# A change to a kernel

A Trainium2 kernel in raw Bass. Each change is traced through the code before it is run; then its result is given, and at the end why.

## The inputs

The reference program's inputs, by name, type and shape:

~~~text
x: float32 [8, 512, 256]
fside_16xSxS_0: float32 [16, 512, 512]
cond_64: float32 [8, 64]
mask_BxS_bk0: bool [8, 512]
L0_cond_g_in: float32 [256]
L0_cond_null_attn_bias: float32 [16]
L0_cond_Wq: float32 [256, 1024]
L0_cond_Wkv: float32 [256, 128]
L0_cond_Wo: float32 [1024, 256]
L0_cond_g_out: float32 [256]
L0_ffn_weight: float32 [256, 256]
L0_ffn_gate_w: float32 [8, 256]
L0_ffn_lora_U: float32 [8, 16, 256]
L0_ffn_lora_V: float32 [8, 256, 16]
~~~

## The kernel

This version passes the check below. Parts that the changes do not touch are left out, as marked.

~~~python
from contextlib import ExitStack
import concourse.bass as bass
from concourse import mybir
ALU = mybir.AluOpType
ACT = mybir.ActivationFunctionType
AX = mybir.AxisListType
F32 = mybir.dt.float32
BF16 = mybir.dt.bfloat16
U8 = mybir.dt.uint8
I32 = mybir.dt.int32
P = 128
B, N, D = 8, 512, 256
H, DH = 16, 64
INNER = H * DH
DC = D // P
MC = INNER // P
QT = N // P
E, R = 8, 16
EPS = 1e-5
SCALE = DH ** -0.5
FAR = 1e30
FW = D + E * R + E
PART = 4
class Layout:
    def __init__(self, late):
        self.late = late
        self.rounds = 1 if late else B
        self.preps = 2 if late else 1
        self.tiles = PART * self.preps
        self.nk = [P if late else P * (t + 1) for t in range(self.tiles)]
        self.k0 = [P * (t % PART) if late else 0 for t in range(self.tiles)]
        self.units = []
        for t in range(self.tiles):
            per = {P: 4, 2 * P: 2}.get(self.nk[t], 1)
            self.units += [(t, h, per) for h in range(0, H, per)]
        self.nu = len(self.units)
        self.first_side = 1 if late else 0
        self.sides = self.tiles + self.first_side
# ... lines 39 to 45 stand in the diff
        for t in range(-self.first_side, self.tiles):
            self.put(u1[t], TILE_STAGES, t, 0)
        self.pairs = []
        for k, batch in enumerate(self.batches):
            self.put(u1[batch[-1]], BATCH_STAGES, batch[-1], k)
# ... lines 51 to 56 left out
        self.f_uses = [x for _, x in self.order if x[0] in ("ffn", "lora")]
    def put(self, start, stages, t, k):
        for lag, name in stages:
            pieces = self.side.setdefault(start + lag, [])
            pieces.append((name, t, k))
# ... lines 62 to 71 stand in the diff
    ctx = ExitStack()
    with ctx:
        def sb(name, shape, dt=F32):
            return ctx.enter_context(nc.sbuf_tensor(name, shape, dt))
        def bank(name):
            return ctx.enter_context(nc.psum_tensor(name, [P, 512], F32))
        def sem(name):
            return ctx.enter_context(nc.semaphore(name))
        x_all = sb("x_all", [P, B, QT, D])
        ident = sb("ident", [P, P])
        wq = sb("wq", [P, DC, INNER])
        wkk = sb("wkk", [P, DC, P])
        wvn = sb("wvn", [P, DC, DH + H])
# ... lines 85 to 87 left out
        g_in = sb("g_in", [P, DC])
        g_out = sb("g_out", [P, DC])
        null_k = sb("null_k", [P, DH])
        null_v = sb("null_v", [P, DH])
        null_vt = sb("null_vt", [P, 1])
        null_ctx = sb("null_ctx", [P, P])
# ... lines 94 to 107 stand in the diff
        attn_t = sb("attn_t", [P, MC, P])
        xt = sb("xt", [P, D])
        xt_t = sb("xt_t", [P, DC, P])
        tg = sb("tg", [P, PART, E * R])
        tg_t = sb("tg_t", [P, PART, P])
        lora_in = sb("lora_in", [P, PART, FW - D])
        stat = sb("stat", [P, 2 * PART, 6])
        mv = sb("mv", [P, 2 * PART, 2])
        rstd = sb("rstd", [P, 2 * PART])
        half = sb("half", [P, 2 * PART])
# ... lines 118 to 123 left out
        flag_f = sb("flag_f", [P, 1])
        flag = sb("flag", [P, 1], I32)
# ... lines 126 to 129 left out
        bias_all = [big[:, s:s + H * P * (j + 1)].rearrange("p (h k) -> p h k", h=H)
                    for j, s in enumerate(starts)]
        o = [0]
        def carve(n):
            o[0] += n
            return big[:, o[0] - n:o[0]]
        bias_late = carve(H * P).rearrange("p (h k) -> p h k", h=H)
# ... lines 137 to 139 left out
        lora_in_late = carve(PART * (FW - D)).rearrange("p (j n) -> p j n", j=PART)
        w_raw = carve(2 * D).rearrange("p (o d) -> p o d", o=2)
        u_raw = carve(D)
        gate_raw = carve(D)
# ... lines 144 to 152 stand in the diff
        x_bank = bank("x_bank")
        o_bank = bank("o_bank")
# ... lines 155 to 168 stand in the diff
            return r * per + n
        def held(eng, r):
            if not isinstance(r, int):
                eng.sem_inc(s["wait_taken"], 1)
        def q_of(p):
            return q_late if p else q_all
        def xn_of(L, t):
            return xn_late[:, t - PART, :] if t >= PART else xn[:, t, :]
        def lora_in_of(L, t0, n):
            if t0 >= PART:
                return lora_in_late[:, t0 - PART:t0 - PART + n, :]
            return lora_in[:, max(t0, 0):max(t0, 0) + n, :]
        def x_use(L, piece):
            return L.x_uses.index(piece)
        def f_use(L, piece):
            return L.f_uses.index(piece)
        def kt_of(p):
# ... lines 186 to 211 stand in the diff
            for c in range(2):
# ... lines 213 to 219 stand in the diff
            eng.wait_ge(s["ident_zero"], 1)
            g.affine_select(out=ident[:, :], in_=ident[:, :], compare_op=ALU.not_equal, fill=1.0, base=0,
                            pattern=[[-1, P]], channel_multiplier=1).then_inc(s["ident_ready"], 1)
            g.memset(pick[:, :], 0.0)
            g.memset(half[:, :], -0.5)
            g.memset(kt_all[:, :, :], 0.0)
# ... lines 226 to 232 stand in the diff
                                null_k[:, None, :].to_broadcast((P, H, DH)), ALU.mult).then_inc(s["wqk_ready"], 1)
            eng.wait_ge(s["bias_neg"], 1)
            g.affine_select(out=bias_late, in_=bias_late, compare_op=ALU.is_ge, fill=FAR, base=0,
                            pattern=[[0, H], [-1, P]], channel_multiplier=1).then_inc(s["bias_ready"], 1)
        def pool_general_bias(eng):
            for j in range(QT):
                eng.wait_ge(s["bias_neg"], 2 + j)
# ... lines 240 to 250 stand in the diff
                    if name == "den":
                        eng.wait_ge(s["p0n_done"], at(r, 2 * L.tiles, i + 1))
                        g.tensor_tensor(null_part[:, hf, :].rearrange("p (h e) -> p h e", h=8),
                                        small[:, 3, hf, :].unsqueeze(2).to_broadcast((P, 8, DH)),
                                        null_v[:, None, :].to_broadcast((P, 8, DH)), ALU.mult).then_inc(s["null_part_done"], 1)
                    if name == "ctx":
                        eng.wait_ge(s["null_part_done"], at(r, 2 * L.tiles, i + 1))
                        eng.wait_ge(s["attn_mul_done"], at(r, 2 * L.tiles, i + 1))
                        g.tensor_tensor(attn[:, hf, :], attn[:, hf, :], null_part[:, hf, :], ALU.add).then_inc(s["attn_done"], 1)
                    if name == "stat":
# ... lines 261 to 297 stand in the diff
            eng.wait_ge(s["vcat_ps"], 1)
# ... lines 299 to 336 stand in the diff
                if n < L.nu:
                    t, h0, per = L.units[n]
                    nk = L.nk[t]
                    if n >= 3:
# ... lines 341 to 352 stand in the diff
                            op1=ALU.min, accum_out=neg_max[:, t % 2, h:h + 1])
                    last.then_inc(s["scores_done"], 1)
                for name, t, hf in L.at(n):
                    i, k, piece = 2 * t + hf, t + L.first_side, (name, t, hf)
                    hs = slice(8 * hf, 8 * hf + 8)
                    if name == "delta":
                        eng.wait_ge(s["scores_done"], at(r, L.nu, L.last_unit[t, hf] + 1))
                        v.tensor_tensor(small[:, 0, hf, :], neg_max[:, t % 2, hs], ns_all[:, t // PART, t % PART, hs],
                                        ALU.subtract).then_inc(s["delta_done"], 1)
# ... lines 362 to 376 left out
                    if name == "stat":
# ... lines 378 to 382 left out
                        eng.wait_ge(s["omv_done"], at(r, L.sides, k + 1))
                        v.tensor_scalar(omv[:, 1:2], omv[:, 1:2], EPS, None, ALU.add).then_inc(s["ovar_done"], 1)
                    if name == "norm":
                        eng.wait_ge(s["orstd_done"], at(r, L.sides, k + 1))
                        v.tensor_scalar(xt[:, :], o_bank[:, 0:D], omv[:, 0:1], orstd[:, 0:1],
                                        ALU.subtract, ALU.mult).then_inc(s["xt_done"], 1)
# ... lines 389 to 407 stand in the diff
                                        ALU.subtract).then_inc(s["gsub_done"], 1)
                    if name == "gate":
                        eng.wait_ge(s["gexp_done"], at(r, len(L.batches), hf + 1))
                        v.tensor_reduce(gate_1[:, 1, 0:nt], gate_s[:, 1, 0:nt, :], axis=AX.X, op=ALU.add).then_inc(s["gsum_done"], 1)
                        eng.wait_ge(s["gsum_done"], at(r, len(L.batches), hf + 1))
                        v.reciprocal(gate_1[:, 2, 0:nt], gate_1[:, 1, 0:nt]).then_inc(s["grec_done"], 1)
                        eng.wait_ge(s["grec_done"], at(r, len(L.batches), hf + 1))
                        v.tensor_tensor(gate_s[:, 0, 0:nt, :], gate_s[:, 1, 0:nt, :], wide[:, 2].to_broadcast((P, nt, E)),
                                        ALU.mult).then_inc(s["gate_done"], 1)
                        eng.wait_ge(s["gate_done"], at(r, len(L.batches), hf + 1))
                        for b in range(nt):
                            last = v.tensor_tensor(tg[:, b, :].rearrange("p (e q) -> p e q", e=E),
                                                   lin[:, b, 0:E * R].rearrange("p (e q) -> p e q", e=E),
                                                   gate_s[:, 0, b, :].unsqueeze(2).to_broadcast((P, E, R)), ALU.mult)
                        last.then_inc(s["tg_done"], 1)
# ... lines 423 to 429 stand in the diff
                            row = y_null[:, None, :]
# ... lines 431 to 436 stand in the diff
                eng.wait_ge(s["xnt_ps"], at(r, 2 * L.preps, 2 * p + 2))
                a.activation(xn_t[:, 1, :], xn_banks[1][:, :], ACT.Copy).then_inc(s["xnt_act"], 1)
                eng.wait_ge(s["k_ps"], at(r, L.preps, p + 1))
                a.activation(kt_of(p)[0:DH, 0, :], c_bank[0][0:DH, :], ACT.Copy)
                a.activation(kt_of(p)[DH:P, 1, :], c_bank[0][DH:P, :], ACT.Copy).then_inc(s["kt_done"], 1)
                for m in range(0, MC, 2):
                    eng.wait_ge(s["q_ps"], at(r, MC * L.preps, MC * p + m + 1))
                    a.activation(q_of(p)[:, m, :], q_banks[m % 4][:, :], ACT.Copy).then_inc(s["q_act"], 1)
            for n in range(L.steps):
# ... lines 446 to 452 left out
                if n < L.nu:
                    t, h0, per = L.units[n]
                    nk = L.nk[t]
# ... lines 456 to 462 left out
                for name, t, hf in L.at(n):
# ... lines 464 to 471 left out
                    if name in ("turn", "xtt", "tgt"):
# ... lines 473 to 475 left out
                        elif name == "xtt":
                            to, w = xt_t[:, :, :], DC
                        else:
                            w = len(L.batches[hf])
                            to = tg_t[:, 0:w, :]
# ... lines 481 to 487 stand in the diff
                for o2 in range(2):
                    pe.transpose(bk[:, o2 * P:(o2 + 1) * P], w_raw[:, o2, cols], ident[:, :])
                pe.transpose(bk[:, D:D + P], u_raw[:, cols], ident[:, :])
                pe.transpose(bk[:, D + P:FW], gate_raw[0:E, cols], ident[0:E, 0:E]).then_inc(s[f"ffn_ps{c}"], 1)
            eng.wait_ge(s["wcat_ready"], 1)
            pe.transpose(o_bank[:, 0:P], v_raw[:, 0, :], ident[:, :])
# ... lines 494 to 501 stand in the diff
                    for j in range(PART):
                        if c == 0:
                            eng.wait_ge(s["xn_done"], at(r, L.tiles, PART * p + j + 1))
                        last = pe.transpose(xn_banks[c][:, j * P:(j + 1) * P], xn_of(L, PART * p + j)[:, c * P:(c + 1) * P], ident[:, :])
                    last.then_inc(s["xnt_ps"], 1)
                eng.wait_ge(s["xnt_dve"], at(r, L.preps, p + 1))
                eng.wait_ge(s["xnt_act"], at(r, L.preps, p + 1))
# ... lines 509 to 515 left out
                for m in range(MC):
                    if first and p == 0 and m == 0:
                        eng.wait_ge(s["wq_scaled"], DC)
                    if m >= 4 or p:
                        eng.wait_ge(s["q_dve" if m % 2 else "q_act"], at(r, 4 * L.preps, 4 * p + m // 2 - 1))
                    for c in range(DC):
                        last = pe.matmul(q_banks[m % 4][:, :], wq[:, c, m * P:(m + 1) * P], xn_t[:, c, :],
# ... lines 523 to 528 stand in the diff
                for j in range(PART):
                    for c in range(DC):
                        last = pe.matmul(c_bank[1][:, j * (DH + H):(j + 1) * (DH + H)], xn_t[:, c, j * P:(j + 1) * P],
                                         wvn[:, c, :], start=(c == 0), stop=(c == DC - 1))
                last.then_inc(s["v_ps"], 1)
        def pe_round(eng, L, r, first):
            pe = nc.tensor
            eng.wait_ge(s["q_act"], at(r, 4 * L.preps, 4 * L.preps))
            eng.wait_ge(s["q_dve"], at(r, 4 * L.preps, 4 * L.preps))
# ... lines 538 to 544 stand in the diff
                eng.wait_ge(s["wcat_ready"], 2)
                eng.wait_ge(s["wo_in"], 16)
            def free_x(piece):
                if x_use(L, piece):
                    eng.wait_ge(s["x_read"], at(r, len(L.x_uses), x_use(L, piece)))
            def free_f(piece):
                if f_use(L, piece):
                    eng.wait_ge(s["f_read"], at(r, len(L.f_uses), f_use(L, piece)))
            for n in range(L.steps):
                if n < L.nu:
                    t, h0, per = L.units[n]
                    nk, k0, p, j = L.nk[t], L.k0[t], t // PART, t % PART
# ... lines 557 to 567 stand in the diff
                    else:
# ... lines 569 to 575 stand in the diff
                    t, h0, per = L.units[u]
                    if u >= 1:
                        eng.wait_ge(s["probs_t_done"], at(r, L.nu, u))
                    eng.wait_ge(s["exp_done"], at(r, L.nu, u + 1))
# ... lines 580 to 582 left out
                if 3 <= n < L.nu + 3:
                    u = n - 3
                    t, h0, per = L.units[u]
# ... lines 586 to 596 left out
                for name, t, hf in L.at(n):
# ... lines 598 to 600 left out
                        eng.wait_ge(s["attn_done"], at(r, 2 * L.tiles, i + 1))
# ... lines 602 to 631 left out
                    if name == "lora":
                        kb, pair = L.pairs[hf]
                        free_f(piece)
                        eng.wait_ge(s["x_read"], at(r, len(L.x_uses), x_use(L, ("tgt", t, kb)) + 1))
                        for b, tile in enumerate(pair):
                            last = pe.matmul(f_bank[:, b * D:(b + 1) * D], tg_t[:, L.batches[kb].index(tile), :], vcat[:, :],
# ... lines 638 to 659 stand in the diff
                eng.wait_ge(s["f_read"], at(r, len(L.f_uses), f_use(L, (name, t, hf)) + 1))
                t0, nt = L.pairs[hf][1][0], len(L.pairs[hf][1])
                if L.late:
                    eng.dma_start(out_d[t0:t0 + nt, (QT - 1) * P:, :].rearrange("t p d -> p t d"),
                                  x_all[:, t0:t0 + nt, QT - 1, :]).then_inc(s["stored"], 16)
                else:
                    rows = out_d[bass.ds(r, 1), t0 * P:(t0 + nt) * P, :]
                    eng.dma_start(rows.rearrange("a (t p) d -> p (a t) d", p=P),
                                  x_all[:, r, t0:t0 + nt, :]).then_inc(s["stored"], 16)
        def paths(eng, late, general, body, finish=lambda L: None):
# ... lines 670 to 677 stand in the diff
                body(ALL, 0, True)
                with eng.Fori(1, B) as r:
                    body(ALL, r, False)
                finish(ALL)
        def nothing():
            pass
        @block.sync
# ... lines 685 to 708 stand in the diff
        "L0_cond_Wkv", "L0_cond_Wo", "L0_cond_g_out", "L0_ffn_weight", "L0_ffn_gate_w", "L0_ffn_lora_U",
        "L0_ffn_lora_V"]
def kernel(**inputs):
    import numpy as np
# ... lines 713 to 725 left out
~~~

## The check

Each version is built for the chip and then run in the instruction-level simulator with its race detector on. The run must end, and the outputs must be finite and agree with the reference within bounds. A version can fail by a data race, a semaphore race, a deadlock, NaN or inf, wrong values, a read of memory that it has not written, or a refusal by the build. The simulator fills memory that was never written with NaN and refuses most reads of bytes that still belong to an earlier tile. The race detector takes semaphore waits and drains, with what follows from them, as order. Queue order serves between TensorE's matmuls and transposes, except in the row-tile case below; on another engine it does not order a compute instruction's write after an earlier compute instruction's read, whatever the distance. It also counts as data races, when nothing orders them, two engines on one PSUM bank and 32-partition quadrant, reads included; two matmuls from different row tiles of one tiling mode into one bank and quadrant; and two Pool instructions in which different Q7 cores both read or both write the same 16 partitions, the cores being counted from each operand's start partition. A wait on an engine's compute instruction covers its earlier compute instructions. Most reads of SBUF or PSUM bytes last written under another tensor's name are refused, padding included.

## Change 1, to the kernel above

~~~diff
--- before.py
+++ after.py
@@ -39,7 +39,7 @@
         self.batches = [[-1], [0, 1, 2, 3], [4, 5], [6, 7]] if late else [[0, 1, 2, 3]]
         self.last_unit = {(t, h // 8): u for u, (t, h, _) in enumerate(self.units)}
         self.side = {}
-        u1 = {-1: -6, **{t: self.last_unit[t, 1] for t in range(self.tiles)}}
+        u1 = {-1: -7, **{t: self.last_unit[t, 1] for t in range(self.tiles)}}
         for t in range(self.tiles):
             for hf in range(2):
                 self.put(self.last_unit[t, hf], HALF_STAGES, t, hf)
@@ -62,10 +62,10 @@
             pieces.sort(key=lambda x: (x[1], STAGE_ORDER.index(x[0]), x[2]))
     def at(self, n):
         return self.side.get(n, ())
-HALF_STAGES = ((0, "delta"), (1, "p0"), (2, "den"), (4, "ctx"), (5, "turn"))
-TILE_STAGES = ((6, "out"), (7, "stat"), (8, "norm"), (9, "xtt"), (10, "ffn"), (11, "base"))
-BATCH_STAGES = ((12, "gmax"), (13, "gexp"), (14, "gate"), (15, "tgt"))
-PAIR_STAGES = ((16, "lora"), (17, "fin"))
+HALF_STAGES = ((0, "delta"), (1, "p0"), (2, "den"), (4, "ctx"), (6, "turn"))
+TILE_STAGES = ((7, "out"), (8, "stat"), (9, "norm"), (10, "xtt"), (11, "ffn"), (12, "base"))
+BATCH_STAGES = ((13, "gmax"), (14, "gexp"), (15, "gate"), (16, "tgt"))
+PAIR_STAGES = ((17, "lora"), (18, "fin"))
 STAGE_ORDER = [name for stages in (HALF_STAGES, TILE_STAGES, BATCH_STAGES, PAIR_STAGES) for _, name in stages]
 def attention_ffn(nc, x_d, bias_d, cond_d, mask_d, g_in_d, nb_d, wq_d, wkv_d, wo_d, g_out_d,
                   w_d, gate_d, u_d, v_d, out_d):
@@ -94,14 +94,17 @@
         null_bias = sb("null_bias", [P, H])
         y_null = sb("y_null", [P, D])
         pick = sb("pick", [P, P], BF16)
-        mask_far = sb("mask_far", [P, B, N], BF16)
-        xn = sb("xn", [P, PART, D])
+        mask_room = sb("mask_room", [P, B * N // 2])
+        mask_far = mask_room[:, :].bitcast(BF16).rearrange("p (b n) -> p b n", b=B)
+        mask_late = mask_room[:, 0:B * P].rearrange("p (b n) -> p b n", b=B)
+        mask_row = sb("mask_row", [1, B, N], U8)
         xn_t = sb("xn_t", [P, DC, N])
         q_all = sb("q_all", [P, MC, N])
         kt_all = sb("kt_all", [P, 2, N])
         v_all = sb("v_all", [P, 2, PART, DH])
         ns_all = sb("ns_all", [P, 2, PART, H])
         probs = sb("probs", [P, 3, 512])
+        xn = probs[:, 0:2, :].rearrange("p a (j d) -> p (a j) d", d=D)
         probs_t = sb("probs_t", [P, 2, 512])
         attn = sb("attn", [P, 2, 512])
         null_part = sb("null_part", [P, 2, 512])
@@ -144,9 +147,8 @@
         v_raw = carve(2 * E * R).rearrange("p (o n) -> p o n", o=2)
         wkv_raw = carve(DC * P).rearrange("p (c n) -> p c n", c=DC)
         wqk = carve(DC * INNER).rearrange("p (c h e) -> p c h e", c=DC, h=H)
-        mask_room = carve(B * N // 4)
-        mask_raw = mask_room.bitcast(U8).rearrange("p (b n) -> p b n", b=B)
-        mask_words = mask_room.bitcast(I32).rearrange("p (b n) -> p b n", b=B)
+        mask_late_raw = carve(B * P // 4).bitcast(U8).rearrange("p (b n) -> p b n", b=B)
+        bias_masked = carve(2 * H * P).rearrange("p (t h k) -> p t h k", t=2, h=H)
         s_bank = [bank("s_bank0"), bank("s_bank1")]
         t_bank = bank("t_bank")
         c_bank = [bank("c_bank0"), bank("c_bank1")]
@@ -155,14 +157,14 @@
         f_bank = bank("f_bank")
         q_banks = s_bank + [t_bank, x_bank]
         xn_banks = [o_bank, f_bank]
-        NAMES = """x_late_in x_rest_in wq_in wkv_in small_in mask_in bias_in bias_in0 bias_in1 bias_in2 bias_in3 wo_in ffn_in
+        NAMES = """x_late_in0 x_late_in1 x_rest_in wq_in wkv_in small_in mask_in mask_late_in bias_masked_ready mask_zero g_in_in null_k_in bias_in bias_in0 bias_in1 bias_in2 bias_in3 wo_in ffn_in
             ident_zero ident_ready consts_ready wq_scaled wkk_ready wqk_ready null_q_ready bias_neg
             bias_ready mask_ready ffn_ps0 ffn_ps1 wcat_ready vcat_ps vcat_ready null_ctx_ready
             stats_done mv_done var_done rstd_done xn_done xnt_ps xnt_dve xnt_act k_ps kt_done v_ps v_done
             q_ps q_act q_dve s_ps scores_done exp_done t_ps probs_t_done pv_done
             delta_done p0_done den_done rden_done p0n_done null_part_done attn_mul_done attn_done
             x_ps x_read o_ps ostat_done omv_done ovar_done orstd_done xt_done
-            f_ps f_read base_added gmax_done gsub_done gexp_done gsum_done grec_done gate_done tg_done rest_done
+            f_ps f_read lora_in_done gmax_done gsub_done gexp_done gsum_done grec_done gate_done tg_done rest_done
             stored rest_stored wait_taken flag_max flag_ready""".split()
         s = {n: sem(n) for n in NAMES}
         def at(r, per, n):
@@ -186,26 +188,16 @@
             return kt_late if p else kt_all
         block = ctx.enter_context(nc.Block())
         def sp_setup(eng):
-            eng.dma_start(x_all[:, :, QT - 1, :],
-                          x_d[:, (QT - 1) * P:, :].rearrange("b p d -> p b d")).then_inc(s["x_late_in"], 16)
-            eng.dma_start(wkv_raw, wkv_d.rearrange("(c p) n -> p c n", c=DC)).then_inc(s["wkv_in"], 16)
-            eng.dma_start(wq[:, :, :], wq_d.rearrange("(c p) n -> p c n", c=DC)).then_inc(s["wq_in"], 16)
+            eng.dma_start(mask_row.rearrange("a b n -> a (b n)"),
+                          mask_d.rearrange("(a b) n -> a (b n)", a=1)).then_inc(s["mask_in"], 16)
+            for k in range(2):
+                eng.dma_start(x_all[:, PART * k:PART * (k + 1), QT - 1, :],
+                              x_d[PART * k:PART * (k + 1), (QT - 1) * P:, :].rearrange("b p d -> p b d")).then_inc(s[f"x_late_in{k}"], 16)
+                if k == 0:
+                    eng.dma_start(wkv_raw, wkv_d.rearrange("(c p) n -> p c n", c=DC)).then_inc(s["wkv_in"], 16)
+                    eng.dma_start(wq[:, :, :], wq_d.rearrange("(c p) n -> p c n", c=DC)).then_inc(s["wq_in"], 16)
             eng.dma_start(bias_late, bias_d[:, (QT - 1) * P:, (QT - 1) * P:]
                           .rearrange("h p k -> p h k")).then_inc(s["bias_in"], 16)
-            for b in range(B):
-                eng.dma_start(x_all[:, b, 0:QT - 1, :],
-                              x_d[b, 0:(QT - 1) * P, :].rearrange("(t p) d -> p t d", p=P)).then_inc(s["x_rest_in"], 16)
-        def act_setup_dma(eng):
-            with nc.allow_non_contiguous_dma("gains and the null value, one word a partition"):
-                eng.dma_start(g_in[:, :], g_in_d.rearrange("(c p) -> p c", c=DC)).then_inc(s["small_in"], 16)
-                eng.dma_start(g_out[:, :], g_out_d.rearrange("(c p) -> p c", c=DC)).then_inc(s["small_in"], 16)
-                for e in range(2):
-                    eng.dma_start(null_vt[e * DH:(e + 1) * DH, :], cond_d[1:2, :].rearrange("a p -> p a")).then_inc(s["small_in"], 16)
-            eng.dma_start(null_k[:, :], cond_d[0:1, :].to_broadcast((P, DH))).then_inc(s["small_in"], 16)
-            eng.dma_start(null_v[:, :], cond_d[1:2, :].to_broadcast((P, DH))).then_inc(s["small_in"], 16)
-            eng.dma_start(null_bias[:, :], nb_d.rearrange("(a h) -> a h", a=1).to_broadcast((P, H))).then_inc(s["small_in"], 16)
-            eng.dma_start(mask_raw.rearrange("p b n -> p (b n)"),
-                          mask_d.rearrange("(a b) n -> a (b n)", a=1).to_broadcast((P, B * N))).then_inc(s["mask_in"], 16)
             eng.dma_start(w_raw, w_d.rearrange("(o p) d -> p o d", p=P)).then_inc(s["ffn_in"], 16)
             eng.dma_start(u_raw, u_d.rearrange("e r d -> (e r) d")).then_inc(s["ffn_in"], 16)
             eng.dma_start(gate_raw[0:E, :], gate_d).then_inc(s["ffn_in"], 16)
@@ -213,7 +205,20 @@
                 eng.dma_start(v_raw[:, c, :].rearrange("p (e r) -> p e r", e=E),
                               v_d[:, c * P:(c + 1) * P, :].rearrange("e p r -> p e r")).then_inc(s["ffn_in"], 16)
             eng.dma_start(wo[:, :, :], wo_d.rearrange("(m p) n -> p m n", m=MC)).then_inc(s["wo_in"], 16)
-        SMALL = 7 * 16
+            for b in range(B):
+                eng.dma_start(x_all[:, b, 0:QT - 1, :],
+                              x_d[b, 0:(QT - 1) * P, :].rearrange("(t p) d -> p t d", p=P)).then_inc(s["x_rest_in"], 16)
+        def act_setup_dma(eng):
+            with nc.allow_non_contiguous_dma("gains and the null value, one word a partition"):
+                eng.dma_start(g_in[:, :], g_in_d.rearrange("(c p) -> p c", c=DC)).then_inc(s["g_in_in"], 16)
+                eng.dma_start(null_k[:, :], cond_d[0:1, :].to_broadcast((P, DH))).then_inc(s["null_k_in"], 16)
+                eng.dma_start(mask_late_raw, mask_d[:, (QT - 1) * P:].unsqueeze(0).to_broadcast((P, B, P))).then_inc(s["mask_late_in"], 16)
+                eng.dma_start(null_bias[:, :], nb_d.rearrange("(a h) -> a h", a=1).to_broadcast((P, H))).then_inc(s["small_in"], 16)
+                eng.dma_start(null_v[:, :], cond_d[1:2, :].to_broadcast((P, DH))).then_inc(s["small_in"], 16)
+                for e in range(2):
+                    eng.dma_start(null_vt[e * DH:(e + 1) * DH, :], cond_d[1:2, :].rearrange("a p -> p a")).then_inc(s["small_in"], 16)
+                eng.dma_start(g_out[:, :], g_out_d.rearrange("(c p) -> p c", c=DC)).then_inc(s["small_in"], 16)
+        SMALL = 5 * 16
         def pool_setup(eng):
             g = nc.gpsimd
             g.memset(ident[:, :], 0.0).then_inc(s["ident_zero"], 1)
@@ -226,7 +231,9 @@
             g.memset(kt_late, 0.0).then_inc(s["consts_ready"], 1)
             eng.wait_ge(s["consts_ready"], 1)
             g.memset(pick[0:1, :], 1.0).then_inc(s["consts_ready"], 1)
-            eng.wait_ge(s["small_in"], SMALL)
+        def pool_null_key(eng):
+            g = nc.gpsimd
+            eng.wait_ge(s["null_k_in"], 16)
             for c in range(DC):
                 eng.wait_ge(s["wq_scaled"], c + 1)
                 g.tensor_tensor(wqk[:, c, :, :], wq[:, c, :].rearrange("p (h e) -> p h e", h=H),
@@ -240,11 +247,28 @@
                 own = bias_all[j][:, :, j * P:(j + 1) * P]
                 nc.gpsimd.affine_select(out=own, in_=own, compare_op=ALU.is_ge, fill=FAR, base=0,
                                         pattern=[[0, H], [-1, P]], channel_multiplier=1).then_inc(s["bias_ready"], 1)
+        def pool_rstd(eng, L, r, p):
+            ts = slice(PART * p, PART * (p + 1))
+            eng.wait_ge(s["var_done"], at(r, L.preps, p + 1))
+            nc.gpsimd.tensor_tensor(rstd[:, ts], mv[:, ts, 1], half[:, ts], ALU.pow).then_inc(s["rstd_done"], 1)
+        def pool_mask(eng, u):
+            t, h0, per = LATE.units[u]
+            if u >= 8:
+                eng.wait_ge(s["scores_done"], u - 7)
+            nc.gpsimd.tensor_tensor(bias_masked[:, t % 2, h0:h0 + per, :], bias_late[:, h0:h0 + per, :],
+                                    mask_late[:, t:t + 1, :].to_broadcast((P, per, P)), ALU.add).then_inc(s["bias_masked_ready"], 1)
+        def pool_late_start(eng):
+            pool_rstd(eng, LATE, 0, 0)
+            pool_rstd(eng, LATE, 0, 1)
+            pool_null_key(eng)
+            eng.wait_ge(s["bias_ready"], 1)
+            eng.wait_ge(s["mask_ready"], 1)
+            for u in range(4):
+                pool_mask(eng, u)
         def pool_round(eng, L, r):
             g = nc.gpsimd
-            eng.wait_ge(s["var_done"], at(r, 1, 1))
-            g.tensor_tensor(rstd[:, 0:L.tiles], mv[:, 0:L.tiles, 1], half[:, 0:L.tiles], ALU.pow).then_inc(s["rstd_done"], 1)
-            rest = 0
+            if L.late:
+                eng.wait_ge(s["small_in"], SMALL)
             for n in range(L.steps):
                 for name, t, hf in L.at(n):
                     i = 2 * t + hf
@@ -261,37 +285,42 @@
                         k = t + L.first_side
                         eng.wait_ge(s["ovar_done"], at(r, L.sides, k + 1))
                         g.tensor_tensor(orstd[:, :], omv[:, 1:2], half[:, 0:1], ALU.pow).then_inc(s["orstd_done"], 1)
-                if L.late and n >= 14 and rest < B:
-                    if rest == 0:
-                        eng.wait_ge(s["f_read"], f_use(L, ("lora", -1, 0)) + 1)
-                        eng.wait_ge(s["x_rest_in"], 16 * B)
-                    part = x_all[:, rest, 0:QT - 1, :]
-                    g.tensor_tensor(part, part, y_null[:, None, :].to_broadcast((P, QT - 1, D)),
-                                    ALU.add).then_inc(s["rest_done"], 1)
-                    rest += 1
-        def dve_setup(eng):
+                if L.late and n + 4 < L.nu:
+                    pool_mask(eng, n + 4)
+        def dve_flag(eng):
             v = nc.vector
-            eng.wait_ge(s["small_in"], SMALL)
+            words = mask_row.rearrange("a b n -> a (b n)").bitcast(I32).rearrange("a (b n) -> a b n", b=B)
+            eng.wait_ge(s["mask_in"], 16)
+            v.tensor_reduce(flag_f[0:1, :], words[:, :, 0:(QT - 1) * P // 4], axis=AX.XY, op=ALU.max).then_inc(s["flag_max"], 1)
+            eng.wait_ge(s["flag_max"], 1)
+            v.tensor_scalar(flag[0:1, :], flag_f[0:1, :], 1.0, None, ALU.min).then_inc(s["flag_ready"], 1)
+        def dve_wkv(eng):
+            v = nc.vector
+            eng.wait_ge(s["g_in_in"], 16)
             eng.wait_ge(s["wkv_in"], 16)
             for c in range(DC):
                 v.tensor_scalar(wkk[:, c, 0:DH], wkv_raw[:, c, 0:DH], g_in[:, c:c + 1], None, ALU.mult)
                 v.tensor_scalar(wkk[:, c, DH:P], wkv_raw[:, c, 0:DH], g_in[:, c:c + 1], None, ALU.mult)
                 last = v.tensor_scalar(wvn[:, c, 0:DH], wkv_raw[:, c, DH:P], g_in[:, c:c + 1], None, ALU.mult)
             last.then_inc(s["wkk_ready"], 1)
+        def dve_wq(eng):
             eng.wait_ge(s["wq_in"], 16)
             for c in range(DC):
-                v.tensor_scalar(wq[:, c, :], wq[:, c, :], g_in[:, c:c + 1], -SCALE, ALU.mult, ALU.mult).then_inc(s["wq_scaled"], 1)
-            v.tensor_copy(null_ctx[:, :], null_vt[:, 0:1].to_broadcast((P, P))).then_inc(s["null_ctx_ready"], 1)
+                nc.vector.tensor_scalar(wq[:, c, :], wq[:, c, :], g_in[:, c:c + 1], -SCALE, ALU.mult, ALU.mult).then_inc(s["wq_scaled"], 1)
+        def dve_bias(eng):
             eng.wait_ge(s["bias_in"], 16)
-            v.tensor_scalar(bias_late, bias_late, -1.0, None, ALU.mult).then_inc(s["bias_neg"], 1)
-            eng.wait_ge(s["mask_in"], 16)
-            v.tensor_reduce(flag_f[0:1, :], mask_words[0:1, :, 0:(QT - 1) * P // 4], axis=AX.XY, op=ALU.max).then_inc(s["flag_max"], 1)
-            eng.wait_ge(s["flag_max"], 1)
-            v.tensor_scalar(flag[0:1, :], flag_f[0:1, :], 1.0, None, ALU.min).then_inc(s["flag_ready"], 1)
-            v.tensor_scalar(mask_far[:, :, (QT - 1) * P:], mask_raw[:, :, (QT - 1) * P:], -FAR, FAR, ALU.mult, ALU.add).then_inc(s["mask_ready"], 1)
+            nc.vector.tensor_scalar(bias_late, bias_late, -1.0, None, ALU.mult).then_inc(s["bias_neg"], 1)
+        def dve_mask_late(eng):
+            eng.wait_ge(s["mask_late_in"], 16)
+            nc.vector.tensor_scalar(mask_late, mask_late_raw, -FAR, FAR, ALU.mult, ALU.add).then_inc(s["mask_ready"], 1)
+        def dve_null_q(eng):
             for c in range(DC):
                 eng.wait_ge(s["wqk_ready"], c + 1)
-                v.tensor_reduce(wvn[:, c, DH:DH + H], wqk[:, c, :, :], axis=AX.X, op=ALU.add).then_inc(s["null_q_ready"], 1)
+                nc.vector.tensor_reduce(wvn[:, c, DH:DH + H], wqk[:, c, :, :], axis=AX.X, op=ALU.add).then_inc(s["null_q_ready"], 1)
+        def dve_ffn(eng):
+            v = nc.vector
+            eng.wait_ge(s["small_in"], SMALL)
+            v.tensor_copy(null_ctx[:, :], null_vt[:, 0:1].to_broadcast((P, P))).then_inc(s["null_ctx_ready"], 1)
             for c, bk in enumerate((o_bank, f_bank)):
                 eng.wait_ge(s[f"ffn_ps{c}"], 1)
                 v.tensor_scalar(wcat[:, c, :], bk[:, 0:FW], g_out[:, c:c + 1], None, ALU.mult).then_inc(s["wcat_ready"], 1)
@@ -299,38 +328,71 @@
             v.tensor_scalar(vcat[:, :], o_bank[:, 0:D], 1.0 / R, None, ALU.mult).then_inc(s["vcat_ready"], 1)
         def dve_general_setup(eng):
             v = nc.vector
-            v.tensor_scalar(mask_far[:, :, 0:(QT - 1) * P], mask_raw[:, :, 0:(QT - 1) * P], -FAR, FAR, ALU.mult, ALU.add).then_inc(s["mask_ready"], 1)
+            dve_wkv(eng)
+            dve_wq(eng)
+            dve_bias(eng)
+            dve_null_q(eng)
+            dve_ffn(eng)
+            v.memset(mask_room[:, :], 0.0).then_inc(s["mask_zero"], 1)
+            eng.wait_ge(s["mask_zero"], 1)
+            v.tensor_scalar(mask_far[0:1, :, :], mask_row[:, :, :], -FAR, FAR, ALU.mult, ALU.add).then_inc(s["mask_ready"], 1)
             for j in range(QT):
                 eng.wait_ge(s[f"bias_in{j}"], 16)
                 v.tensor_scalar(bias_all[j], bias_all[j], -1.0, None, ALU.mult).then_inc(s["bias_neg"], 1)
-        def dve_norm_in(eng, L, r):
+            for k in range(2):
+                eng.wait_ge(s[f"x_late_in{k}"], 16)
+            eng.wait_ge(s["x_rest_in"], 16 * B)
+        def dve_stats(eng, L, r, p):
             v = nc.vector
-            for t in range(L.tiles):
+            ts = range(PART * p, PART * (p + 1))
+            if L.late:
+                eng.wait_ge(s[f"x_late_in{p}"], 16)
+            for t in ts:
                 xin = x_all[:, t, QT - 1, :] if L.late else x_all[:, r, t, :]
                 v.bn_stats(stat[:, t, :], xin).then_inc(s["stats_done"], 1)
-            for t in range(L.tiles):
+            for t in ts:
                 eng.wait_ge(s["stats_done"], at(r, L.tiles, t + 1))
                 held(eng, r)
                 v.bn_aggr(mv[:, t, :], stat[:, t, :]).then_inc(s["mv_done"], 1)
-            eng.wait_ge(s["mv_done"], at(r, L.tiles, L.tiles))
-            v.tensor_scalar(mv[:, 0:L.tiles, 1], mv[:, 0:L.tiles, 1], EPS, None, ALU.add).then_inc(s["var_done"], 1)
-            eng.wait_ge(s["rstd_done"], at(r, 1, 1))
-            for t in range(L.tiles):
+            eng.wait_ge(s["mv_done"], at(r, L.tiles, ts[-1] + 1))
+            v.tensor_scalar(mv[:, ts[0]:ts[-1] + 1, 1], mv[:, ts[0]:ts[-1] + 1, 1], EPS, None, ALU.add).then_inc(s["var_done"], 1)
+        def dve_norm(eng, L, r, p):
+            v = nc.vector
+            eng.wait_ge(s["rstd_done"], at(r, L.preps, p + 1))
+            for t in range(PART * p, PART * (p + 1)):
                 xin = x_all[:, t, QT - 1, :] if L.late else x_all[:, r, t, :]
                 v.tensor_scalar(xn_of(L, t), xin, mv[:, t, 0:1], rstd[:, t:t + 1], ALU.subtract, ALU.mult).then_inc(s["xn_done"], 1)
-        def dve_project(eng, L, r):
+        def dve_project(eng, L, r, p, between=()):
             v = nc.vector
-            for p in range(L.preps):
-                eng.wait_ge(s["xnt_ps"], at(r, 2 * L.preps, 2 * p + 1))
-                v.tensor_copy(xn_t[:, 0, :], xn_banks[0][:, :]).then_inc(s["xnt_dve"], 1)
-                for m in range(1, MC, 2):
-                    eng.wait_ge(s["q_ps"], at(r, MC * L.preps, MC * p + m + 1))
-                    v.tensor_copy(q_of(p)[:, m, :], q_banks[m % 4][:, :]).then_inc(s["q_dve"], 1)
-                eng.wait_ge(s["v_ps"], at(r, L.preps, p + 1))
-                both = c_bank[1][:, 0:PART * (DH + H)].rearrange("p (j n) -> p j n", j=PART)
-                v.tensor_copy(v_all[:, p, :, :], both[:, :, 0:DH])
-                v.tensor_tensor(ns_all[:, p, :, :], both[:, :, DH:], null_bias[:, None, :].to_broadcast((P, PART, H)),
-                                ALU.subtract).then_inc(s["v_done"], 1)
+            eng.wait_ge(s["xnt_ps"], at(r, 2 * L.preps, 2 * p + 1))
+            v.tensor_copy(xn_t[:, 0, :], xn_banks[0][:, :]).then_inc(s["xnt_dve"], 1)
+            for m in range(1, MC, 2):
+                eng.wait_ge(s["q_ps"], at(r, MC * L.preps, MC * p + m + 1))
+                v.tensor_copy(q_of(p)[:, m, :], q_banks[m % 4][:, :]).then_inc(s["q_dve"], 1)
+                if m // 2 < len(between):
+                    between[m // 2](eng)
+            eng.wait_ge(s["v_ps"], at(r, L.preps, p + 1))
+            both = c_bank[1][:, 0:PART * (DH + H)].rearrange("p (j n) -> p j n", j=PART)
+            v.tensor_copy(v_all[:, p, :, :], both[:, :, 0:DH])
+            v.tensor_tensor(ns_all[:, p, :, :], both[:, :, DH:], null_bias[:, None, :].to_broadcast((P, PART, H)),
+                            ALU.subtract).then_inc(s["v_done"], 1)
+        def dve_late_start(eng):
+            dve_stats(eng, LATE, 0, 0)
+            dve_wkv(eng)
+            dve_norm(eng, LATE, 0, 0)
+            dve_wq(eng)
+            dve_stats(eng, LATE, 0, 1)
+            dve_norm(eng, LATE, 0, 1)
+            dve_project(eng, LATE, 0, 0, (dve_bias, dve_mask_late, dve_null_q))
+            dve_ffn(eng)
+            dve_project(eng, LATE, 0, 1)
+        def dve_rest(eng, b):
+            if b == 0:
+                eng.wait_ge(s["f_read"], f_use(LATE, ("lora", -1, 0)) + 1)
+                eng.wait_ge(s["x_rest_in"], 16 * B)
+            part = x_all[:, b, 0:QT - 1, :]
+            nc.vector.tensor_tensor(part, part, y_null[:, None, :].to_broadcast((P, QT - 1, D)),
+                                    ALU.add).then_inc(s["rest_done"], 1)
         def dve_round(eng, L, r):
             v = nc.vector
             for n in range(L.steps):
@@ -341,12 +403,15 @@
                         eng.wait_ge(s["t_ps"], at(r, L.nu, n - 2))
                     if n == 0:
                         eng.wait_ge(s["v_done"], at(r, L.preps, L.preps))
-                        eng.wait_ge(s["bias_ready"], 1 if L.late else 1 + QT)
+                        if not L.late:
+                            eng.wait_ge(s["bias_ready"], 1 + QT)
+                    if L.late:
+                        eng.wait_ge(s["bias_masked_ready"], n + 1)
                     eng.wait_ge(s["s_ps"], at(r, L.nu, n + 1))
                     held(eng, r)
                     for i in range(per):
                         h = h0 + i
-                        bias = bias_late[:, h, :] if L.late else bias_all[t][:, h, :]
+                        bias = bias_masked[:, t % 2, h, :] if L.late else bias_all[t][:, h, :]
                         last = v.tensor_tensor_reduce(
                             out=probs[:, n % 3, i * nk:(i + 1) * nk], in0=s_bank[n % 2][:, i * nk:(i + 1) * nk],
                             in1=bias, scale=1.0, scalar=ns_all[:, t // PART, t % PART, h:h + 1], op0=ALU.add,
@@ -389,19 +454,19 @@
                     if name == "base":
                         use = f_use(L, ("ffn", t, 0))
                         eng.wait_ge(s["f_ps"], at(r, len(L.f_uses), use + 1))
+                        v.tensor_copy(lora_in_of(L, t, 1)[:, 0, :], f_bank[:, D:FW]).then_inc(s["lora_in_done"], 1)
                         if t < 0:
-                            v.tensor_copy(y_null[:, :], f_bank[:, 0:D]).then_inc(s["base_added"], 1)
+                            v.tensor_copy(y_null[:, :], f_bank[:, 0:D]).then_inc(s["f_read"], 1)
                         else:
                             row = x_all[:, t, QT - 1, :] if L.late else x_all[:, r, t, :]
-                            v.tensor_tensor(row, f_bank[:, 0:D], row, ALU.add).then_inc(s["base_added"], 1)
-                        v.tensor_copy(lora_in_of(L, t, 1)[:, 0, :], f_bank[:, D:FW]).then_inc(s["f_read"], 1)
+                            v.tensor_tensor(row, f_bank[:, 0:D], row, ALU.add).then_inc(s["f_read"], 1)
                     if name in ("gmax", "gate"):
                         batch = L.batches[hf]
                         nt = len(batch)
                         lin = lora_in_of(L, batch[0], nt)
                         wide = gate_1[:, :, 0:nt].unsqueeze(3)
                     if name == "gmax":
-                        eng.wait_ge(s["f_read"], at(r, len(L.f_uses), f_use(L, ("ffn", batch[-1], 0)) + 1))
+                        eng.wait_ge(s["lora_in_done"], at(r, L.sides, L.first_side + batch[-1] + 1))
                         v.tensor_reduce(gate_1[:, 0, 0:nt], lin[:, :, E * R:], axis=AX.X, op=ALU.max).then_inc(s["gmax_done"], 1)
                         eng.wait_ge(s["gmax_done"], at(r, len(L.batches), hf + 1))
                         v.tensor_tensor(gate_s[:, 0, 0:nt, :], lin[:, :, E * R:], wide[:, 0].to_broadcast((P, nt, E)),
@@ -423,7 +488,7 @@
                     if name == "fin":
                         kb, pair = L.pairs[hf]
                         use = f_use(L, ("lora", t, hf))
-                        eng.wait_ge(s["base_added"], at(r, L.sides, L.first_side + pair[-1] + 1))
+                        eng.wait_ge(s["f_read"], at(r, len(L.f_uses), f_use(L, ("ffn", pair[-1], 0)) + 1))
                         eng.wait_ge(s["f_ps"], at(r, len(L.f_uses), use + 1))
                         t0, nt = pair[0], len(pair)
                         if t0 < 0:
@@ -431,6 +496,8 @@
                         else:
                             row = x_all[:, t0:t0 + nt, QT - 1, :] if L.late else x_all[:, r, t0:t0 + nt, :]
                         v.tensor_tensor(row, f_bank[:, 0:nt * D].rearrange("p (b d) -> p b d", b=nt), row, ALU.add).then_inc(s["f_read"], 1)
+                if L.late and 8 <= n < 8 + B:
+                    dve_rest(eng, n - 8)
         def act_round(eng, L, r):
             a = nc.scalar
             for p in range(L.preps):
@@ -481,7 +548,6 @@
                         a.activation(to, x_bank[:, 0:w * P].rearrange("p (m q) -> p m q", m=w), ACT.Copy).then_inc(s["x_read"], 1)
         def pe_setup(eng):
             pe = nc.tensor
-            eng.wait_ge(s["ident_ready"], 1)
             eng.wait_ge(s["ffn_in"], 16 * 5)
             for c, bk in enumerate((o_bank, f_bank)):
                 cols = slice(c * P, (c + 1) * P)
@@ -494,8 +560,12 @@
             pe.transpose(o_bank[:, P:D], v_raw[:, 1, :], ident[:, :]).then_inc(s["vcat_ps"], 1)
         def pe_project(eng, L, r, first):
             pe = nc.tensor
+            if first:
+                eng.wait_ge(s["ident_ready"], 1)
             for p in range(L.preps):
                 if p:
+                    eng.wait_ge(s["vcat_ready"], 1)
+                    eng.wait_ge(s["wcat_ready"], 2)
                     eng.wait_ge(s["xnt_dve"], at(r, L.preps, p))
                     eng.wait_ge(s["xnt_act"], at(r, L.preps, p))
                 for c in range(DC):
@@ -523,6 +593,7 @@
                                          start=(c == 0), stop=(c == DC - 1))
                     last.then_inc(s["q_ps"], 1)
                 if first and p == 0:
+                    pe_setup(eng)
                     eng.wait_ge(s["null_q_ready"], DC)
                 if p:
                     eng.wait_ge(s["v_done"], at(r, L.preps, p))
@@ -538,7 +609,8 @@
             eng.wait_ge(s["kt_done"], at(r, L.preps, L.preps))
             eng.wait_ge(s["v_done"], at(r, L.preps, L.preps))
             if first:
-                eng.wait_ge(s["mask_ready"], 1 if L.late else 2)
+                if not L.late:
+                    eng.wait_ge(s["mask_ready"], 1)
                 eng.wait_ge(s["consts_ready"], 2)
                 eng.wait_ge(s["null_ctx_ready"], 1)
                 eng.wait_ge(s["vcat_ready"], 1)
@@ -557,11 +629,9 @@
                     bk = s_bank[n % 2]
                     if n >= 2:
                         eng.wait_ge(s["scores_done"], at(r, L.nu, n - 1))
-                    if L.late:
-                        far = mask_far[:, t, (QT - 1) * P:]
-                    else:
-                        far = mask_far[:, r, 0:nk]
-                    pe.matmul(bk[:, 0:per * nk], pick[:, :], far.unsqueeze(1).to_broadcast((P, per, nk)), start=True, stop=False)
+                    if not L.late:
+                        pe.matmul(bk[:, 0:per * nk], pick[:, :], mask_far[:, r, 0:nk].unsqueeze(1).to_broadcast((P, per, nk)),
+                                  start=True, stop=False)
                     if per == 1:
                         last = pe.matmul(bk[:, 0:nk], q_of(p)[:, h0 // 2, j * P:(j + 1) * P],
                                          kt_of(p)[:, h0 % 2, k0:k0 + nk], start=False, stop=True)
@@ -569,7 +639,7 @@
                         for i in range(0, per, 2):
                             last = pe.matmul(bk[:, i * nk:(i + 2) * nk].rearrange("p (e k) -> p e k", e=2),
                                              q_of(p)[:, (h0 + i) // 2, j * P:(j + 1) * P],
-                                             kt_of(p)[:, :, k0:k0 + nk], start=False, stop=(i == per - 2))
+                                             kt_of(p)[:, :, k0:k0 + nk], start=L.late, stop=(L.late or i == per - 2))
                     last.then_inc(s["s_ps"], 1)
                 if 2 <= n < L.nu + 2:
                     u = n - 2
@@ -638,22 +708,21 @@
                                              start=True, stop=True)
                         last.then_inc(s["f_ps"], 1)
         LATE, ALL = Layout(True), Layout(False)
-        def act_late_store(eng):
-            for b in range(B):
-                eng.wait_ge(s["rest_done"], b + 1)
-                eng.dma_start(out_d[b, 0:(QT - 1) * P, :].rearrange("(t p) d -> p t d", p=P),
-                              x_all[:, b, 0:QT - 1, :]).then_inc(s["rest_stored"], 16)
-            eng.wait_ge(s["rest_stored"], 16 * B)
         def sp_general_bias(eng):
             eng.wait_ge(s["bias_ready"], 1)
             eng.wait_ge(s["vcat_ready"], 1)
             eng.wait_ge(s["null_q_ready"], DC)
-            eng.wait_ge(s["mask_ready"], 2)
+            eng.wait_ge(s["mask_late_in"], 16)
             eng.wait_ge(s["consts_ready"], 2)
             for j in range(QT):
                 eng.dma_start(bias_all[j], bias_d[:, j * P:(j + 1) * P, 0:(j + 1) * P]
                               .rearrange("h p k -> p h k")).then_inc(s[f"bias_in{j}"], 16)
         def sp_round(eng, L, r):
+            if L.late:
+                for b in range(B):
+                    eng.wait_ge(s["rest_done"], b + 1)
+                    eng.dma_start(out_d[b, 0:(QT - 1) * P, :].rearrange("(t p) d -> p t d", p=P),
+                                  x_all[:, b, 0:QT - 1, :]).then_inc(s["stored"], 16)
             for name, t, hf in L.f_uses:
                 if name == "ffn" or t < 0:
                     continue
@@ -670,8 +739,8 @@
             eng.wait_ge(s["flag_ready"], 1)
             early = eng.value_load(flag[0:1, 0:1], min_val=0, max_val=1)
             with eng.If(early == 0):
+                late()
                 body(LATE, 0, True)
-                late()
                 finish(LATE)
             with eng.Else():
                 general()
@@ -685,24 +754,24 @@
         def _(sp):
             sp_setup(sp)
             paths(sp, nothing, lambda: sp_general_bias(sp), lambda L, r, first: sp_round(sp, L, r),
-                  lambda L: sp.wait_ge(s["stored"], 16 * (B // 2 if L.late else B * QT // 2)))
+                  lambda L: sp.wait_ge(s["stored"], 16 * (B + B // 2 if L.late else B * QT // 2)))
         @block.gpsimd
         def _(pool):
             pool_setup(pool)
-            paths(pool, nothing, lambda: pool_general_bias(pool), lambda L, r, first: pool_round(pool, L, r))
+            paths(pool, lambda: pool_late_start(pool), lambda: (pool_null_key(pool), pool_general_bias(pool)),
+                  lambda L, r, first: (None if L.late else pool_rstd(pool, L, r, 0), pool_round(pool, L, r)))
         @block.scalar
         def _(act):
             act_setup_dma(act)
-            paths(act, lambda: act_late_store(act), nothing, lambda L, r, first: act_round(act, L, r))
+            paths(act, nothing, nothing, lambda L, r, first: act_round(act, L, r))
         @block.vector
         def _(dve):
-            dve.wait_ge(s["x_late_in"], 16)
-            dve_setup(dve)
-            paths(dve, nothing, lambda: dve_general_setup(dve), lambda L, r, first: (
-                dve_norm_in(dve, L, r), dve_project(dve, L, r), dve_round(dve, L, r)))
+            dve_flag(dve)
+            paths(dve, lambda: dve_late_start(dve), lambda: dve_general_setup(dve), lambda L, r, first: (
+                None if L.late else (dve_stats(dve, L, r, 0), dve_norm(dve, L, r, 0), dve_project(dve, L, r, 0)),
+                dve_round(dve, L, r)))
         @block.tensor
         def _(pe):
-            pe_setup(pe)
             paths(pe, nothing, nothing, lambda L, r, first: (
                 pe_project(pe, L, r, first), pe_round(pe, L, r, first)))
 _INS = ["x", "fside_16xSxS_0", "cond_64", "mask_BxS_bk0", "L0_cond_g_in", "L0_cond_null_attn_bias", "L0_cond_Wq",
~~~

### Trace

1. Hunks in order.
- Layout: `u1[-1]` goes from -6 to -7, and "turn" and every later stage lag moves up by one.
- SBUF: `mask_far` becomes a view of the new `mask_room`, `mask_late` views the same tensor, `mask_row` is new, and `xn` becomes a view of `probs` slots 0 and 1.
- Carves: `mask_late_raw` and `bias_masked` replace the old raw mask.
- Semaphores: `x_late_in0/1`, `mask_late_in`, `bias_masked_ready`, `mask_zero`, `g_in_in`, `null_k_in` and `lora_in_done` arrive; `base_added` goes.
- SP and ACT setup: DMAs are reordered and `SMALL` becomes 5*16.
- Pool: `pool_null_key`, `pool_rstd`, `pool_mask` and `pool_late_start` are added, and the rest-add leaves for DVE.
- DVE: setup is split into functions, with `dve_late_start`, `dve_general_setup` and `dve_rest`; `base` swaps its two reads.
- PE: `pe_setup` moves inside `pe_project`, the late path drops the mask matmul and uses `start=L.late`.
- Stores: the rest stores move to SP, and `paths` runs `late()` before `body`.

2. Lags. Side tile -1 has start -7: "out" is at 0, "stat" 1, "norm" 2, "xtt" 3, "ffn" 4, "base" 5. Batch 0 has "gmax" at 6, "gexp" 7, "gate" 8 and "tgt" 9. These steps equal the old ones. `PAIR_STAGES` put "lora" at 17 and "fin" at 18 after the pair's start; the line giving that start is left out.

3. Space in `big`. General biases take 16*128*(1+2+3+4) = 20480 words. `bias_masked` is 2*16*128 = 4096 words and `mask_late_raw` is 256 words, in place of 1024. Growth is 3328 words inside `big`. The declaration and some carves are left out; the visible carves plus plausible late q, xn and kt views stay near 16700 words. Outside `big`, `mask_room` is 8192 bytes as before, `mask_row` adds 4096 bytes and the old `xn` gave 4096 back. No overflow shows.

4. `xn` over `probs`. Could round r+1's norm hit probabilities still being read? `xn` covers slots 0 and 1. PE transposes of the last units precede the last "lora" on PE's queue, and DVE passes `f_ps` for that "lora" in "fin" before the next norm. In the other direction, DVE writes scores into `probs` only after `v_ps`, which follows the transposes of `xn`. Both directions are ordered.

5. `bias_masked` slots. Unit u has t = u//4 and slot t%2, so unit 8 overwrites unit 0's part. Unit 8 waits `scores_done >= 1`, unit 31 waits 24, which is unit 23's count. Units 0 to 3 come from `pool_late_start`; Pool step 0 makes unit 4 and step 27 makes unit 31. DVE waits `bias_masked_ready` n+1. The pairing is exact.

6. Accumulation flags, late path: each matmul covers two heads, 256 columns, with `start=True, stop=True`. Two such writes share one bank. The second clears the first's written-bits, not its data, and nothing accumulates afterwards. The values stand.

7. Late prologue, front part. DVE: flag, stats of tiles 0 to 3 after `x_late_in0`, `wkk`, norm after `rstd_done >= 1`, `wq`, stats and norm of tiles 4 to 7 after `rstd_done >= 2`. Pool: rstd 0 waits `var_done` 1, rstd 1 waits `var_done` 2, then the null key. The inserted `def pool_null_key` takes over the remaining body of `pool_setup`, including `eng.wait_ge(s["bias_neg"], 1)`, so Pool does not block on bias before rstd. `half` is written before the `kt_late` memset, and the `consts_ready` 1 wait covers it. This part moves.

8. Late project, p = 0. DVE copies q for m = 1, 3, 5, 7. Its `between` tuple is `(dve_bias, dve_mask_late, dve_null_q)`: bias after m=1, late mask after m=3, null q after m=5, nothing after m=7. `wqk_ready` 2 comes from Pool before Pool's `bias_neg` wait, so `dve_null_q` completes. The next DVE line is `eng.wait_ge(s["v_ps"], at(r, L.preps, p + 1))`, that is `v_ps >= 1`. Only after this function returns does `dve_late_start` call `dve_ffn(eng)`.

9. Who increments `v_ps`? PE, in `pe_project` at p = 0, after the V matmuls. Before them stands `if first and p == 0: pe_setup(eng)`. Inside `pe_setup` PE waits `ffn_in` 80, transposes into `o_bank` and `f_bank`, increments `ffn_ps0` and `ffn_ps1`, then executes `eng.wait_ge(s["wcat_ready"], 1)` ahead of `pe.transpose(o_bank[:, 0:P], v_raw[:, 0, :], ident[:, :])`.

`wcat_ready` is incremented on one line only, in `dve_ffn`: `v.tensor_scalar(wcat[:, c, :], bk[:, 0:FW], ...)`. So PE holds at `wcat_ready` 0 and cannot reach the V matmuls, while DVE holds at `v_ps` 0 and cannot reach `dve_ffn`. Could an unshown line help? Lines 509 to 515 lie before the q matmuls and do not alter the order on either queue. The cycle is closed by printed lines and holds on every schedule. In the old order both setup parts preceded the projections, so the waits met.

10. General path, same question. `dve_general_setup` calls `dve_ffn`, which waits `ffn_ps0 >= 1`. PE reaches `pe_setup` only after the `xn` transposes, which wait `xn_done >= 1`; that comes from `dve_norm` in the body, after `dve_general_setup`. PE waits for DVE and DVE for PE. Whichever way the flag goes, the run stops.

11. Further on, `dve_rest` at step 8 waits `f_read >= f_use(("lora", -1, 0)) + 1`. Only DVE increments `f_read`: "base" of tile -1 at step 5, then "fin". If the pair starts at -7, "fin" is at step 11, so DVE would wait on its own later instruction. The pair's start is in lines left out, so this is secondary; it is the same class of fault.

12. Other places. With `base` swapped, `f_read` is attached to the later read of `f_bank`, which covers the `lora_in` copy. `gmax` waits the matching `lora_in_done` count. PE's p = 1 transposes into `o_bank` and `f_bank` wait `vcat_ready` and `wcat_ready` 2, which fits. SP's final count B + B//2 = 12 stores matches 8 rest stores plus 4 pairs. In the general path, `mask_room` is zeroed and waited on before row 0 is written.

13. Weighing. The cycle of `v_ps` and `wcat_ready` is met in the late prologue, before any score; the cycle of `ffn_ps0` and `xn_done` is met at the start of the general path. Both are certain. No race, unwritten read or illegal operand was found on the way there. The forecast is a deadlock, most likely seen as PE stopped at `wcat_ready` and DVE at `v_ps`.

Verdict before the run: it deadlocks (chance of passing: 2 in 100).

### Result

The version deadlocked.

~~~text
DeadlockException: Deadlock detected!
simulate(): machine quiescent with 71 timeline(s) still parked — deadlock:
  core 0 I-1750: parked on SemWait { wait: SyncWait { sync_type: semaphore, id: 145, ant_name: Some("v_ps"), wait_mode: sem_ge_imm, wait_value: Some(1), wait_reg: None }, receive_overhead_ns: 7 }
  core 0 I-209: parked on SemWait { wait: SyncWait { sync_type: semaphore, id: 169, ant_name: Some("ovar_done"), wait_mode: sem_ge_imm, wait_value: Some(1), wait_reg: None }, receive_overhead_ns: 35 }
[cut]
~~~

## Trying a fix

Steps 8 and 9 found it: I-1750's `v_ps` 1 is DVE before `dve_ffn`; I-209's `ovar_done` 1 is Pool downstream; the rest is cut. Step 10's cycle and step 11's likely one need mending too. A repair can give PE its `wcat_ready` before DVE asks for `v_ps`.

~~~diff
--- before.py
+++ after.py
@@ -384,6 +384,5 @@
             dve_stats(eng, LATE, 0, 1)
             dve_norm(eng, LATE, 0, 1)
-            dve_project(eng, LATE, 0, 0, (dve_bias, dve_mask_late, dve_null_q))
-            dve_ffn(eng)
+            dve_project(eng, LATE, 0, 0, (dve_bias, dve_mask_late, dve_null_q, dve_ffn))
             dve_project(eng, LATE, 0, 1)
         def dve_rest(eng, b):
@@ -497,6 +496,6 @@
                             row = x_all[:, t0:t0 + nt, QT - 1, :] if L.late else x_all[:, r, t0:t0 + nt, :]
                         v.tensor_tensor(row, f_bank[:, 0:nt * D].rearrange("p (b d) -> p b d", b=nt), row, ALU.add).then_inc(s["f_read"], 1)
-                if L.late and 8 <= n < 8 + B:
-                    dve_rest(eng, n - 8)
+                if L.late and 14 <= n < 14 + B:
+                    dve_rest(eng, n - 14)
         def act_round(eng, L, r):
             a = nc.scalar
@@ -594,5 +593,6 @@
                     last.then_inc(s["q_ps"], 1)
                 if first and p == 0:
-                    pe_setup(eng)
+                    if L.late:
+                        pe_setup(eng)
                     eng.wait_ge(s["null_q_ready"], DC)
                 if p:
@@ -773,5 +773,5 @@
         @block.tensor
         def _(pe):
-            paths(pe, nothing, nothing, lambda L, r, first: (
+            paths(pe, nothing, lambda: (pe.wait_ge(s["ident_ready"], 1), pe_setup(pe)), lambda L, r, first: (
                 pe_project(pe, L, r, first), pe_round(pe, L, r, first)))
 _INS = ["x", "fside_16xSxS_0", "cond_64", "mask_BxS_bk0", "L0_cond_g_in", "L0_cond_null_attn_bias", "L0_cond_Wq",
~~~

`dve_ffn` now runs after the m=7 copy, when PE has all its `q_dve` counts and enters `pe_setup`. On the general path `pe_setup` precedes the projection, and `xn_done` orders the reuse of `o_bank` and `f_bank`. The rest-adds start at step 14, likely three steps after "fin" of tile -1. The remaining risk is a race or wrong value that the deadlock hid, in the overlaid `probs` or the left-out lines. Chance of passing: 77 in 100.

The patched version failed with a data race.

~~~text
RaceCondition: Single-core race (core 0)
WRITE(null_part) without proper synchronization with prior op READ(null_part) which is Pool instruction #31, but this WRITE is only synchronized with Pool instructions through #30.
Prior Instruction I-221 :  PL TensorTensor wait:S[attn_mul_done]>=1 out=[dt.float32@attn_set:[[1024, 128], [1, 512]]] in=[dt.float32@attn_set:[[1024, 128], [1, 512]], dt.float32@null_part_set:[[1024, 128], [1, 512]]] op=AluOpType.add  update:S[attn_done]++1
Current Instruction I-230 :  PL TensorTensor wait:S[p0n_done]>=3 out=[dt.float32@null_part_set:[[1024, 128], [1, 512]]] in=[dt.float32@small_set+48:[[80, 128], [1, 8], [0, 64]], dt.float32@null_v_set:[[64, 128], [0, 8], [1, 64]]] op=AluOpType.mult  update:S[null_part_done]++1
~~~

### A second try, on top of the first

The first fault is gone: the run passes the prologue and races among the late units. The prior op I-221 is Pool's "ctx" add, reading `null_part`; the current I-230, waiting `p0n_done` 3, is "den" for i = 2, writing half 0 again. Both are Pool, so queue order does not serve. Half 0 of tile 0 ends at unit 1, of tile 1 at unit 5: "ctx" is at step 5, "den" at 7. With "turn" at lag 5, PE waited `attn_done` 1 at step 6, before `s_ps` 8 and DVE's step 7. Change 1's lag 6 puts it at step 7, behind that matmul. Pool must wait for the slot's last add: count i - 1. A wait keeps the new lag. General halves lie six or more units apart and need none.

~~~diff
--- before.py
+++ after.py
@@ -275,4 +275,6 @@
                     if name == "den":
                         eng.wait_ge(s["p0n_done"], at(r, 2 * L.tiles, i + 1))
+                        if L.late and i >= 2:
+                            eng.wait_ge(s["attn_done"], i - 1)
                         g.tensor_tensor(null_part[:, hf, :].rearrange("p (h e) -> p h e", h=8),
                                         small[:, 3, hf, :].unsqueeze(2).to_broadcast((P, 8, DH)),
~~~

Pool issued the add of i - 2 two steps earlier, so the wait meets its count without a cycle, and it orders every late reuse of a `null_part` half. DVE's rewrite of `small` slot 3 is covered by `bias_masked_ready`, and at the tail by `orstd_done`. The remaining risk is another order that "turn" at lag 5 gave silently, in a left-out line such as the PV matmuls, or a fault on the general path. Chance of passing: 69 in 100.

The patched version passed the check.

The run confirms the late path, the one whose messages were shown; the patched version was not run on a chip. The patch cures both faults shown. No message shows the general branch, so moving `pe_setup` there is unproven; on that path it stands ahead of the projection again, as before the change. Starting the rest-adds at step 14, six steps later than in the change, rests on a guess at left-out lines, as do the forecast's account of `small` slot 3 and the placing of `p0n_done` 3 in VectorE's step 7.

## Why change 1 failed

The deciding rule comes from the code: each engine's own waits stand in program order and can close a circle. A chip would hang too, since the hang page of the Trainium skill lists unsatisfiable semaphore waits as a cause.

The second rule is the check's: on Pool, queue order does not order a write after an earlier read. By the GPSIMD page of the Trainium skill, each Q7 core serves its own 16 partitions of every instruction and starts the next when its share is done. The "ctx" add and the "den" write both cover all 128 partitions from partition 0, so the wait on `attn_done` may satisfy only the check.

The trace in hindsight. Step 9 decided it, with step 8 supplying VectorE's order. The result settles which branch ran: `v_ps` can be VectorE's stop only on the late path, since the general one would stop at `ffn_ps0` first.

Step 11's second fault is likely real, but no run showed it: "fin" at 11 would come after the wait at step 8, and the patched version starts `dve_rest` at 14. The pair's start there, and the 16700 words in step 3, rested on left-out lines.

Missed: step 2 checked the lags of tile -1 only, not what the later "turn" does to the next tile's "den" on the late path. The `null_part` race then showed in a run, once the deadlock was gone.

To carry over. When work that waits for another engine or signals to it is moved on an engine's queue, write each engine's waits and increments in program order and check that no wait ahead of an awaited increment, on the partner or through a third engine, needs something that this engine issues only after its own wait. Do so for each branch. When a stage is moved to a later step, check also which reuse of a buffer its waits had ordered.
